# A change to a kernel

A Trainium2 kernel in raw Bass. Each change is traced through the code before it is run; then its result is given, and at the end why.

## The inputs

The reference program's inputs, by name, type and shape:

~~~text
x: float32 [1250, 1024]
src: int32 [20000]
dst: int32 [20000]
edge_type_8: int32 [20000]
L0_gnn_rms_w: float32 [1024]
L0_gnn_W_down: float32 [1024, 256]
L0_gnn_Wl: float32 [256, 256]
L0_gnn_Wr: float32 [256, 256]
L0_gnn_att: float32 [4, 64]
L0_gnn_W_up: float32 [256, 1024]
L1_gnn_W: float32 [1024, 1024]
L1_gnn_a: float32 [1, 2048]
L2_gnn_weight: float32 [8, 1024, 1024]
L2_gnn_root: float32 [1024, 1024]
L2_gnn_bias: float32 [1024]
L2_gnn_w_gate: float32 [2048, 1024]
L2_gnn_b_gate: float32 [1024]
L3_gnn_W: float32 [1024, 1024]
L3_gnn_b: float32 [1024]
~~~

## The kernel

This version passes the check below. Parts that the changes do not touch are left out, as marked.

~~~python
import concourse.bass as bass
from concourse import mybir
from contextlib import ExitStack
F32 = mybir.dt.float32
F32R = mybir.dt.float32r
F16 = mybir.dt.float16
I32 = mybir.dt.int32
ALU = mybir.AluOpType
ACT = mybir.ActivationFunctionType
AX = mybir.AxisListType
P = 128
N = 1250
D = 1024
E = 20000
NT = -(-N // P)
NP = NT * P
TAIL = N - (NT - 1) * P
KD = D // P
HALF = 512
R = 8
HID, H, DH = 256, 4, 64
HK = HID // P
EP = 125
EC = E // EP
SB = 32
NS = NP // SB
CA = EC + NT
# ... lines 28 to 38 left out
QT = 4
QE = QT * P
# ... lines 41 to 43 left out
REC = 3
XB = 4
LN_EPS = 1e-5
class Phase(ExitStack):
    def __init__(self, nc):
        super().__init__()
        self.nc, self.sems = nc, []
        self.callback(self.clear)
    def sem(self, name):
        self.sems.append(self.nc.alloc_semaphore(name))
        return self.sems[-1]
    def clear(self):
        self.nc.clear_and_free_semaphores(self.sems)
        self.nc.all_engine_barrier()
class Count:
    def __init__(self, sem):
        self.sem, self.n = sem, 0
    def up(self, instruction, by=1):
        instruction.then_inc(self.sem, by)
# ... lines 63 to 77 stand in the diff
        self.lo_ready = sem("lo_ready")
        self.used = sem("used")
        self.h_read = sem("h_read")
    def turn(self, pe, ident, b):
        pe.wait_ge(self.h_ready, b + 1)
        for half in range(2):
            if b >= self.deep:
                pe.wait_ge(self.lo_ready, 2 * (b - self.deep) + half + 1)
            for k in range(4):
                last = self.nc.tensor.transpose(self.ps[2 * (b % self.deep) + half][:, k * P:(k + 1) * P],
                                                self.h[:, b % 2, (4 * half + k) * P:(4 * half + k + 1) * P], ident)
            last.then_inc(self.turned, 1)
    def part_hi(self, act, b):
        for half in range(2):
            act.wait_ge(self.turned, 2 * b + half + 1)
            if b >= 2 and half == 0:
                act.wait_ge(self.used, b - 1)
            self.nc.scalar.activation(self.hi[:, b % 2, 4 * half:4 * half + 4, :].rearrange("p k n -> p (k n)"),
                                      self.ps[2 * (b % self.deep) + half][:, :], ACT.Copy).then_inc(self.hi_ready, 1)
    def part_lo(self, dve, b):
        for half in range(2):
            dve.wait_ge(self.hi_ready, 2 * b + half + 1)
            self.nc.vector.tensor_tensor(self.lo[:, b % 2, 4 * half:4 * half + 4, :].rearrange("p k n -> p (k n)"),
                                         self.ps[2 * (b % self.deep) + half][:, :],
                                         self.hi[:, b % 2, 4 * half:4 * half + 4, :].rearrange("p k n -> p (k n)").bitcast(F32),
                                         ALU.subtract).then_inc(self.lo_ready, 1)
    def product(self, pe, b, w_hi, w_lo, banks, width=D, w_ready=None, between=None):
# ... lines 105 to 117 left out
        last.then_inc(self.used, 1)
        return last
class Norm:
    def __init__(self, nc, sb):
        self.nc = nc
        self.parts, self.mv = sb("parts", [P, NT, 2, 6]), sb("mv", [P, NT, 2])
        self.var, self.std = sb("var", [P, NT]), sb("std", [P, NT])
        self.rstd, self.shift = sb("rstd", [P, NT]), sb("shift", [P, NT])
    def begin(self, ctx, tag):
        self.s_var, self.s_std = ctx.sem(tag + "_var"), ctx.sem(tag + "_std")
        self.s_rstd, self.s_ready = ctx.sem(tag + "_rstd"), ctx.sem(tag + "_norm_ready")
    def tile(self, X, b, link):
        self.nc.vector.bn_stats(self.parts[:, b, 0, :], X[:, b, 0:HALF])
        link(self.nc.vector.bn_stats(self.parts[:, b, 1, :], X[:, b, HALF:D]))
        link(self.nc.vector.bn_aggr(self.mv[:, b, :], self.parts[:, b, :, :].rearrange("p a c -> p (a c)")))
    def vector(self, dve):
        self.nc.vector.tensor_scalar_add(self.var[:, :], self.mv[:, :, 1], LN_EPS).then_inc(self.s_var, 1)
        dve.wait_ge(self.s_std, 1)
        self.nc.vector.reciprocal(self.rstd[:, :], self.std[:, :]).then_inc(self.s_rstd, 1)
# ... lines 137 to 142 stand in the diff
        act.wait_ge(self.s_ready, 1)
def act_h(nc, act, ln, X, s, b):
    if b >= 2:
        act.wait_ge(ln.turned, 2 * (b - 2) + 2)
# ... lines 147 to 157 stand in the diff
        self.hi_out = sem("hi_out")
        self.lo_out = sem("lo_out")
    def load(self, sp, ks=range(KD)):
        for k in ks:
            if k >= self.slots:
                sp.wait_ge(self.lo_out, k - self.slots + 1)
            sp.dma_start(self.stage[:, k % self.slots, :], self.dram[k * P:(k + 1) * P, :]).then_inc(self.loaded[k % self.slots], 16)
    def part_hi(self, act, k):
        act.wait_ge(self.loaded[k % self.slots], 16 * (k // self.slots + 1))
        self.nc.scalar.activation(self.hi[:, k, :], self.stage[:, k % self.slots, :], ACT.Copy).then_inc(self.hi_out, 1)
    def part_lo(self, dve, k):
        dve.wait_ge(self.hi_out, k + 1)
        self.nc.vector.tensor_tensor(self.lo[:, k, :], self.stage[:, k % self.slots, :], self.hi[:, k, :].bitcast(F32),
                                     ALU.subtract).then_inc(self.lo_out, 1)
def row_broadcast(dram_row, width):
    return dram_row.rearrange("(a n) -> a n", a=1).to_broadcast([P, width])
def nodes_phase(nc, a, t, cst, X, ps, keep, st):
    with Phase(nc) as ctx:
        def sb(name, shape, dt=F32):
            return ctx.enter_context(nc.sbuf_tensor("e_" + name, shape, dt))
        def sem(name):
            return ctx.sem("e_" + name)
        ident, tri, along16 = cst["ident"], cst["tri"], cst["along16"]
        ln = LayerNormRelu(ctx, nc, "n0", ps, deep=1)
# ... lines 182 to 204 left out
        base16, first = sb("base16", [P, NS], F16), sb("first", [P, 1])
# ... lines 206 to 210 left out
        RING = 6
# ... lines 212 to 222 left out
        s_x = [sem(f"x_in{i}") for i in range(NT)]
        s_w, s_edges, s_rms = sem("w_in"), sem("edges_in"), sem("rms_in")
# ... lines 225 to 231 left out
        s_chain = sem("v_chain")
# ... lines 233 to 242 left out
        WB = 4
        def puts_by(b, step):
            return 4 * b + step + 1
        block = ctx.enter_context(nc.Block())
        @block.sync
        def _(sp):
# ... lines 249 to 251 left out
            for b in range(NT):
                rows = P if b < NT - 1 else TAIL
# ... lines 254 to 267 left out
        def _(pool):
# ... lines 269 to 276 left out
            for g, cs in enumerate(GROUPS):
                n, r, cut = len(cs), g % RING, slice(cs[0], cs[-1] + 1)
# ... lines 279 to 325 left out
        def _(dve):
            chain = Count(s_chain)
            def link(ins):
                chain.up(ins)
                dve.wait_ge(s_chain, chain.n)
# ... lines 331 to 361 left out
                nc.vector.tensor_scalar(keep["last"][:, :], ps[1][:, 65:65 + NS], -1.0, None, ALU.add)
# ... lines 363 to 370 left out
            def rank(g):
                n = (min(3 * g + 3, NS) - 3 * g) * CA
                dve.wait_ge(s_where, g + 1)
                ins = nc.vector.tensor_tensor((acc if g == 0 else prod)[:, 0:n], ps[2 + g % WB][:, 0:n],
# ... lines 375 to 433 left out
            def put(g):
                cs, r = GROUPS[g], g % RING
                n, cut = len(cs), slice(cs[0], cs[-1] + 1)
# ... lines 437 to 460 left out
            for b in range(NT):
                dve.wait_ge(s_x[b], 16)
                st.tile(X, b, link)
# ... lines 464 to 619 left out
def softmax_phase(nc, a, t, cst, ps, keep):
    with Phase(nc) as ctx:
        def sb(name, shape, dt=F32):
            return ctx.enter_context(nc.sbuf_tensor("m_" + name, shape, dt))
        def sem(name):
            return ctx.sem("m_" + name)
        ident, ident16 = cst["ident"], cst["ident16"]
        lsrc, bqs, rst, oh, att, hist = (keep[n] for n in ("lsrc", "bqs", "rst", "oh", "att", "hist"))
        mask = sb("mask", [P, LS, SB], BF16)
        NG, NX, NO, EARLY = 8, 4, 4, 16
# ... lines 630 to 633 left out
        raw, lg, spread = sb("raw", [P, 4 * H]), sb("lg", [P, 4 * H]), sb("spread", [P, 2, 4, H, SB])
# ... lines 635 to 639 left out
        s_rep, s_oht, s_z, s_min = sem("one_hots_turned"), sem("one_hots_out"), sem("targets_spread"), sem("least_taken")
        s_lg, s_v, s_run, s_exp = sem("logits_spread"), sem("logits_turned"), sem("running_max"), sem("exp_done")
        s_pt, s_pto, s_e, s_eo = sem("p_turned"), sem("p_out"), sem("sums_done"), sem("sums_out")
        s_d, s_f, s_scan = sem("rescale_logs"), sem("rescales"), sem("joined")
        s_chain = sem("v_chain")
        rep, zb, vb, pb, eb = ps[0], (ps[1], ps[2]), (ps[3], ps[4]), ps[5], (ps[6], ps[7])
        block = ctx.enter_context(nc.Block())
# ... lines 647 to 702 left out
            def link(ins):
                chain.up(ins)
                dve.wait_ge(s_chain, chain.n)
# ... lines 706 to 800 left out
def up_phase(nc, a, t, cst, X, ps, keep, st):
    with Phase(nc) as ctx:
        def sb(name, shape, dt=F32):
            return ctx.enter_context(nc.sbuf_tensor("u_" + name, shape, dt))
        def sem(name):
            return ctx.sem("u_" + name)
        ident, along16 = cst["ident"], cst["along16"]
        lsrc, bqs, dls, last, hist = keep["lsrc"], keep["bqs"], keep["dls"], keep["last"], keep["hist"]
        NR = 3
# ... lines 810 to 819 left out
        s_w, s_whi, s_wlo, s_tab, s_tab_g = sem("wu_in"), sem("wu_hi_out"), sem("wu_lo_out"), sem("tab_in"), sem("tab_in_g")
        s_norm, s_aT, s_hi, s_lo, s_up, s_xadd = sem("agg_normed"), sem("agg_turned"), sem("agg_hi"), sem("agg_lo"), sem("up_done"), sem("x_added")
        s_one, s_cmm, s_cout = sem("one_hots"), sem("counted"), sem("counts_copied")
        s_out = [sem(f"pairs_out{r}") for r in range(NR)]
        s_chain, s_iota = sem("v_chain"), sem("iota")
        block = ctx.enter_context(nc.Block())
# ... lines 826 to 842 left out
        def _(pool):
            nc.gpsimd.iota(row_i[:, :], pattern=[[1, 1]], base=0, channel_multiplier=1).then_inc(s_iota, 1)
            for s in range(MINE, NS):
                n = nc.gpsimd.value_load(last[0:1, s:s + 1], min_val=0, max_val=LS - 1)
                pool.dma_start(tab[:, s, :], hist[:, bass.ds(n, 1), :].rearrange("p n d -> p (n d)")).then_inc(s_tab_g, 16)
# ... lines 848 to 869 left out
            def link(ins):
                chain.up(ins)
                dve.wait_ge(s_chain, chain.n)
# ... lines 873 to 957 left out
def product_phase(nc, a, t, cst, X, ps, st, tag, weight, finish, keep, new_norm=True):
    with Phase(nc) as ctx:
        ln = LayerNormRelu(ctx, nc, tag, ps, deep=1)
# ... lines 961 to 966 left out
        CHUNKS, HN, WIDE = P // 2, LS // 2, 2 * CW
        CUTS = [(0, CW), (CW, CW)]
        GROUPS = [(c, j) for c in range(CHUNKS) for j in range(len(CUTS))]
        c_in = ctx.enter_context(nc.sbuf_tensor(tag + "_c_in", [P, 3, 2, WIDE], F16))
# ... lines 971 to 973 left out
        block = ctx.enter_context(nc.Block())
# ... lines 975 to 995 left out
        def _(pool):
            f.gpsimd(pool)
# ... lines 998 to 1063 left out
    def __init__(self, nc, ctx, ln, done, ps, X):
        self.nc, self.ln, self.done, self.ps, self.X = nc, ln, done, ps, X
        self.make(ctx)
# ... lines 1067 to 1076 left out
    def scalar(self, act, b):
        pass
    def vector(self, dve, b):
        pass
    def vector_end(self, dve):
        pass
def attention_phase(nc, a, t, cst, X, ps, st, h1, al, ar, keep):
    a_row = a["L1_gnn_a"].rearrange("a n -> (a n)")
    class F(Finish):
        def make(self, ctx):
            def sem(name):
                return ctx.sem("a_" + name)
            self.vec = ctx.enter_context(nc.sbuf_tensor("a_vec", [P, 2 * D], F32))
            self.prod = ctx.enter_context(nc.sbuf_tensor("a_prod", [P, D], F32))
# ... lines 1091 to 1095 left out
        def scalar(self, act, b):
            act.wait_ge(self.ln.used, b + 1)
            for n in range(2):
                last = nc.scalar.activation(h1[:, b, n * HALF:(n + 1) * HALF], self.bank(b, n)[:, :], ACT.Copy)
            last.then_inc(self.done, 1)
# ... lines 1101 to 1117 left out
def neighbour_phase(nc, a, t, cst, X, ps, st, h1, al, ar, dinv, keep):
    with Phase(nc) as ctx:
        def sb(name, shape, dt=F32):
            return ctx.enter_context(nc.sbuf_tensor("q_" + name, shape, dt))
        def sem(name):
            return ctx.sem("q_" + name)
        ident, ones = cst["ident"], cst["ones"]
# ... lines 1125 to 1141 left out
        s_chain, s_u, s_ex, s_pr = sem("v_chain"), sem("u_ready"), sem("ex_ready"), sem("p_ready")
        s_phi, s_plo, s_hhi, s_hlo = sem("p_hi_out"), sem("p_lo_out"), sem("h1_hi_out"), sem("h1_lo_out")
        s_agg, s_neg, s_en, s_x, s_out = sem("agg_done"), sem("neg_ready"), sem("exp_ready"), sem("x_ready"), sem("x_out")
        s_bank, s_listed = sem("banks_read"), sem("listed")
        block = ctx.enter_context(nc.Block())
# ... lines 1147 to 1165 left out
        def _(pool):
            list_puts(nc, pool, t, keep, s_listed, range(PUTS_A1, EC))
# ... lines 1168 to 1209 left out
            def link(ins):
                chain.up(ins)
                dve.wait_ge(s_chain, chain.n)
# ... lines 1213 to 1275 left out
        def _(pe):
# ... lines 1277 to 1286 left out
            for b in range(NT):
# ... lines 1288 to 1292 left out
                for k in range(NT):
# ... lines 1294 to 1298 left out
                    hi, lo = p_hi[:, b % 2, k, :], p_lo[:, b % 2, k, :]
# ... lines 1300 to 1306 left out
def relations_phase(nc, a, t, cst, X, ps, st, keep):
    with Phase(nc) as ctx:
        def sb(name, shape, dt=F32):
            return ctx.enter_context(nc.sbuf_tensor("r_" + name, shape, dt))
        def sem(name):
            return ctx.sem("r_" + name)
        ident, along, bq = cst["ident"], cst["along"], keep["bq"]
# ... lines 1314 to 1317 left out
        WS, YB, GB, CB, HB = 4, 3, 2 * QT, 2, 6
# ... lines 1319 to 1329 left out
        stage = sb("stage", [P, WS, HALF])
        w_hi, w_lo = sb("w_hi", [P, KD, HALF], F32R), sb("w_lo", [P, KD, HALF], F32R)
# ... lines 1332 to 1336 left out
        oh, bias = early[:, :].rearrange("p (u e) -> p u e", e=QE), early[:, :].bitcast(F32)
# ... lines 1338 to 1342 left out
        s_h, s_turned, s_hi, s_lo, s_h2out = sem("h_ready"), sem("h_turned"), sem("hT_hi"), sem("hT_lo"), sem("h2_out")
        s_w, s_whi, s_wlo, s_wfree = [sem(f"w_in{i}") for i in range(WS)], sem("w_hi_out"), sem("w_lo_out"), sem("w_used")
        s_prod, s_yev, s_dev, s_yout = sem("products"), sem("y_copied"), sem("u_or_z_read"), [sem(f"y_out{i}") for i in range(YB)]
        s_meta, s_split, s_bias, s_u0 = sem("list_in"), sem("list_split"), sem("gate_bias_in"), sem("bias_in")
        s_chain = sem("v_chain")
# ... lines 1348 to 1350 left out
        block = ctx.enter_context(nc.Block())
# ... lines 1352 to 1417 left out
        def _(act):
# ... lines 1419 to 1425 left out
            def w_part(n):
                act.wait_ge(s_w[n % WS], 16 * (n // WS + 1))
                if n >= KD:
                    act.wait_ge(s_wfree, n - KD + 1)
                nc.scalar.activation(w_hi[:, n % KD, :], stage[:, n % WS, :], ACT.Copy).then_inc(s_whi, 1)
# ... lines 1431 to 1470 left out
        def _(dve):
            chain = Count(s_chain)
            def link(ins):
                chain.up(ins)
                dve.wait_ge(s_chain, chain.n)
# ... lines 1476 to 1484 left out
            def w_part(n):
                dve.wait_ge(s_whi, n + 1)
                nc.vector.tensor_tensor(w_lo[:, n % KD, :], stage[:, n % WS, :], w_hi[:, n % KD, :].bitcast(F32), ALU.subtract).then_inc(s_wlo, 1)
            def one_hots(i, u):
                cols = slice(i * QT, (i + 1) * QT)
# ... lines 1490 to 1533 left out
            def read(s):
                w, b = divmod(s, NT)
                cut = slice((w % 2) * HALF, (w % 2 + 1) * HALF)
# ... lines 1537 to 1589 left out
        def _(pe):
            def turn(b):
# ... lines 1592 to 1628 left out
            for s in range(SLOTS):
# ... lines 1630 to 1636 left out
                for k in range(KD):
                    if b == 0:
                        pe.wait_ge(s_wlo, w * KD + k + 1)
                    if w == 0 and k % 4 == 0:
                        pe.wait_ge(s_lo, 2 * b + k // 4 + 1)
                    rows = slice(b * P, (b + 1) * P)
                    nc.tensor.matmul(ps[s % 4][:, :], hT_hi[:, k, rows], w_hi[:, k, :], start=(k == 0), stop=False)
                    nc.tensor.matmul(ps[s % 4][:, :], hT_hi[:, k, rows], w_lo[:, k, :], start=False, stop=False)
                    last = nc.tensor.matmul(ps[s % 4][:, :], hT_lo[:, k, rows], w_hi[:, k, :], start=False, stop=(k == KD - 1))
# ... lines 1646 to 1651 left out
                        count(3 * (s - C0) + k // 4)
                if b == NT - 1:
                    pe.wait_ge(s_wfree, (w + 1) * KD)
                    nc.tensor.sem_inc(s_prod, 1)
                else:
                    last.then_inc(s_prod, 1)
                if 0 <= 3 * (s - C0) + 2 < NQ:
# ... lines 1659 to 1693 stand in the diff
                        w.part_hi(act, k)
                for n in range(2):
                    if b == 0:
                        w.part_hi(act, n)
# ... lines 1698 to 1707 stand in the diff
            def link(ins_):
                chain.up(ins_)
                dve.wait_ge(s_chain, chain.n)
# ... lines 1711 to 1755 stand in the diff
                    turn(b + 1)
                if b >= 2:
                    pe.wait_ge(s_z, b - 1)
                for k in range(KD):
                    if b == 0:
# ... lines 1761 to 1912 stand in the diff
        pads, along_i = ctx.enter_context(nc.sbuf_tensor("cst_pads", [P, LT, REC], I32)), ctx.enter_context(nc.sbuf_tensor("cst_along", [P, P], I32))
        block = ctx.enter_context(nc.Block())
        @block.sync
        def _(sp):
            sp.wait_ge(s_pads, 3)
            sp.dma_start(t["list"].rearrange("(p t) w -> p (t w)", p=P), pads[:, :, :].rearrange("p t w -> p (t w)")).then_inc(s_filled, 16)
            sp.wait_ge(s_filled, 16)
        @block.gpsimd
        def _(pool):
            nc.gpsimd.iota(pads[:, :, :], pattern=[[0, LT], [0, REC]], base=0, channel_multiplier=R).then_inc(s_pads, 1)
            nc.gpsimd.memset(cst["ident"][:, :], 0.0).then_inc(s_set, 1)
# ... lines 1924 to 1935 left out
        def _(dve):
            nc.vector.memset(cst["ones"][:, :], 1.0)
            nc.vector.memset(cst["ones16"][:, :], 1.0)
            dve.wait_ge(s_sel, 2)
            nc.vector.tensor_copy(cst["ident16"][:, :], cst["ident"][:, :])
            nc.vector.tensor_copy(cst["along"][:, :], along_i[:, :])
def gnn_kernel(nc, a, out, stop=None):
    t = {"xl": nc.dram_tensor("t_xl", [NP, XL], F32, kind="Internal").ap(),
         "xr": nc.dram_tensor("t_xr", [NP, 2 * HID], F32, kind="Internal").ap(),
         "list": nc.dram_tensor("t_list", [LT * P, REC], I32, kind="Internal").ap(),
         "inv": nc.dram_tensor("t_inv", [NP * R, 1], F32, kind="Internal").ap(),
         "y0": nc.dram_tensor("t_y0", [NP * R, HALF], F32, kind="Internal").ap(),
         "y1": nc.dram_tensor("t_y1", [NP * R, HALF], F32, kind="Internal").ap(),
         "counts": nc.dram_tensor("t_counts", [NP, NP], F32, kind="Internal").ap(),
         "tiles": nc.dram_tensor("t_tiles", [LS, P * CW], F16, kind="Internal").ap()}
    for n in ("x2", "x3", "h2", "zx"):
        t[n] = nc.dram_tensor("t_" + n, [NP, D], F32, kind="Internal").ap()
    with Phase(nc) as ctx:
        def sb(name, shape, dt=F32):
            return ctx.enter_context(nc.sbuf_tensor(name, shape, dt))
# ... lines 1956 to 1961 stand in the diff
        st = Norm(nc, sb)
        keep = {"bq": sb("bq", [P, NQ], I32), "sel": sb("sel", [P, 2, NS], F16)}
        with nc.sbuf_tensor("rec", [P, EC, REC], I32) as rec, nc.sbuf_tensor("cell", [P, EC], I32) as cell:
            keep["rec"], keep["cell"] = rec, cell
            with ExitStack() as lists:
                def listed(name, shape, dt=F32):
                    return lists.enter_context(nc.sbuf_tensor(name, shape, dt))
# ... lines 1969 to 1971 left out
                keep["dls16"] = listed("dls16", [P, LS], F16)
                keep["oh"], keep["last"] = listed("oh", [P, LS, SB], F16), listed("last", [P, NS], I32)
                nodes_phase(nc, a, t, cst, X, ps, keep, st)
                keep["hist"] = listed("hist", [P, LS, HD])
                softmax_phase(nc, a, t, cst, ps, keep)
                up_phase(nc, a, t, cst, X, ps, keep, st)
            with nc.sbuf_tensor("h1", [P, NT, D], F32) as h1:
# ... lines 1979 to 1987 stand in the diff
    import numpy as _np
    import concourse.bacc as _bacc
    from concourse import mybir as _mybir
    from concourse.bass_utils import run_bass_kernel_spmd as _run
    nc = _bacc.Bacc("TRN2", target_bir_lowering=False, num_devices=1)
    arrays, args = {}, {}
    for name in _INS:
        x = _np.ascontiguousarray(inputs[name])
        arrays[f"in_{name}_dram"] = x
        args[name] = nc.dram_tensor(f"in_{name}_dram", x.shape, _mybir.dt.from_np(x.dtype), kind="ExternalInput").ap()
    out = nc.dram_tensor("out_0_dram", (N, D), _mybir.dt.float32, kind="ExternalOutput").ap()
# ... lines 1999 to 2001 left out
~~~

## The check

Each version is built for the chip and then run in the instruction-level simulator with its race detector on. The run must end, and the outputs must be finite and agree with the reference within bounds. A version can fail by a data race, a semaphore race, a deadlock, NaN or inf, wrong values, a read of memory that it has not written, or a refusal by the build. The simulator fills memory that was never written with NaN and refuses most reads of bytes that still belong to an earlier tile. The race detector takes semaphore waits and drains, with what follows from them, as order. Queue order serves between TensorE's matmuls and transposes, except in the row-tile case below; on another engine it does not order a compute instruction's write after an earlier compute instruction's read, whatever the distance. It also counts as data races, when nothing orders them, two engines on one PSUM bank and 32-partition quadrant, reads included; two matmuls from different row tiles of one tiling mode into one bank and quadrant; and two Pool instructions in which different Q7 cores both read or both write the same 16 partitions, the cores being counted from each operand's start partition. A wait on an engine's compute instruction covers its earlier compute instructions. Most reads of SBUF or PSUM bytes last written under another tensor's name are refused, padding included.

## Change 1, to the kernel above

~~~diff
--- before.py
+++ after.py
@@ -63,15 +63,14 @@
         self.n += by
         return self.n
 class LayerNormRelu:
-    def __init__(self, ctx, nc, tag, ps, deep=2):
+    def __init__(self, ctx, nc, tag, ps, deep=2, bufs=None):
         def sem(name):
             return ctx.sem(f"{tag}_{name}")
         def sb(name, shape, dt):
             return ctx.enter_context(nc.sbuf_tensor(f"{tag}_{name}", shape, dt))
         self.nc, self.ps, self.deep = nc, ps, deep
-        self.h = sb("h", [P, 2, D], F32)
-        self.hi = sb("hi", [P, 2, KD, P], F32R)
-        self.lo = sb("lo", [P, 2, KD, P], F32R)
+        self.h, self.hi, self.lo = bufs if bufs is not None else (
+            sb("h", [P, 2, D], F32), sb("hi", [P, 2, KD, P], F32R), sb("lo", [P, 2, KD, P], F32R))
         self.h_ready = sem("h_ready")
         self.turned = sem("turned")
         self.hi_ready = sem("hi_ready")
@@ -137,6 +136,17 @@
         dve.wait_ge(self.s_rstd, 1)
         self.nc.vector.scalar_tensor_tensor(out=self.shift[:, :], in0=self.mv[:, :, 0], scalar=-1.0, in1=self.rstd[:, :],
                                             op0=ALU.mult, op1=ALU.mult).then_inc(self.s_ready, 1)
+    def part_var(self, cols):
+        self.nc.vector.tensor_scalar_add(self.var[:, cols], self.mv[:, cols, 1], LN_EPS).then_inc(self.s_var, 1)
+    def part_vector(self, dve, cols, i):
+        dve.wait_ge(self.s_std, i + 1)
+        self.nc.vector.reciprocal(self.rstd[:, cols], self.std[:, cols]).then_inc(self.s_rstd, 1)
+        dve.wait_ge(self.s_rstd, i + 1)
+        self.nc.vector.scalar_tensor_tensor(out=self.shift[:, cols], in0=self.mv[:, cols, 0], scalar=-1.0, in1=self.rstd[:, cols],
+                                            op0=ALU.mult, op1=ALU.mult).then_inc(self.s_ready, 1)
+    def part_scalar(self, act, cols, i):
+        act.wait_ge(self.s_var, i + 1)
+        self.nc.scalar.activation(self.std[:, cols], self.var[:, cols], ACT.Sqrt).then_inc(self.s_std, 1)
     def scalar(self, act):
         act.wait_ge(self.s_var, 1)
         self.nc.scalar.activation(self.std[:, :], self.var[:, :], ACT.Sqrt).then_inc(self.s_std, 1)
@@ -147,11 +157,11 @@
     nc.scalar.activation(ln.h[:, b % 2, :], X[:, b, :], ACT.Relu, bias=s.shift[:, b:b + 1],
                          scale=s.rstd[:, b:b + 1]).then_inc(ln.h_ready, 1)
 class Weights:
-    def __init__(self, ctx, nc, tag, dram, width=D, slots=4):
+    def __init__(self, ctx, nc, tag, dram, width=D, slots=4, stage=None):
         def sem(name):
             return ctx.sem(f"{tag}_{name}")
         self.nc, self.dram, self.slots = nc, dram, slots
-        self.stage = ctx.enter_context(nc.sbuf_tensor(f"{tag}_stage", [P, slots, width], F32))
+        self.stage = ctx.enter_context(nc.sbuf_tensor(f"{tag}_stage", [P, slots, width], F32)) if stage is None else stage
         self.hi = ctx.enter_context(nc.sbuf_tensor(f"{tag}_hi", [P, KD, width], F32R))
         self.lo = ctx.enter_context(nc.sbuf_tensor(f"{tag}_lo", [P, KD, width], F32R))
         self.loaded = [sem(f"loaded{i}") for i in range(slots)]
@@ -1659,35 +1669,113 @@
                     count(3 * (s - C0) + 2)
                 for n in quads_at(2 * s + 1):
                     sums(n)
-def gate_phase(nc, a, t, cst, X, ps, st):
+def tail_phase(nc, a, t, cst, X, x_at, ps, st, dinv, out):
     with Phase(nc) as ctx:
         def sb(name, shape, dt=F32):
             return ctx.enter_context(nc.sbuf_tensor("z_" + name, shape, dt))
+        def at_next():
+            return -(-nc.sbuf_base // 32) * 32
+        def placed(name, shape, dt, offset):
+            return nc.alloc_sbuf_tensor_at("z_" + name, shape, dt, offset=offset)
         def sem(name):
             return ctx.sem("z_" + name)
-        w = Weights(ctx, nc, "zw", a["L2_gnn_w_gate"][0:D, :])
+        ident = cst["ident"]
+        st.begin(ctx, "l3s")
+        stage = sb("stage", [P, 4, D])
+        wa_hi, wa_lo = sb("wa_hi", [P, KD, HALF], F32R), sb("wa_lo", [P, KD, HALF], F32R)
+        h = sb("h", [P, 2, D])
         hi, lo = sb("hi", [P, 2, KD, P], F32R), sb("lo", [P, 2, KD, P], F32R)
-        th = sb("th", [P, 2, D])
+        w_at = at_next()
+        w = Weights(ctx, nc, "zw", a["L2_gnn_w_gate"][0:D, :], stage=stage)
+        in_at = at_next()
         ins = {n: sb(n, [P, 2, D]) for n in ("zx", "h2", "x2")}
+        sb("behind", [P, 2 * NP - 2 * D])
+        ROW = 4 * D
+        wb_hi, wb_lo = placed("wb_hi", [P, KD, HALF], F32R, w_at), placed("wb_lo", [P, KD, HALF], F32R, w_at + 4 * ROW)
+        y_lo, y_hi = placed("y_lo", [P, NT, D], F32R, in_at - 8 * ROW), placed("y_hi", [P, NT, D], F32R, x_at)
+        v, bias = ins["h2"], stage[:, 0, :]
+        c_first = placed("c", [P, 2, NP], F32R, in_at + 4 * ROW)
+        ln = LayerNormRelu(ctx, nc, "l3", ps, bufs=(h, hi, lo))
         arrived = [sem("in0"), sem("in1")]
         s_turn, s_hi, s_lo, s_mm, s_th, s_z, s_x, s_out = (sem(n) for n in (
-            "turned", "hi_out", "lo_out", "product_done", "tanh_ready", "z_ready", "x_ready", "x_out"))
+            "turned", "hi_out", "lo_out", "product_done", "tanh_ready", "z_ready", "x_ready", "x3_out"))
+        s_in, s_wturn, s_whi, s_wlo, s_bias = [sem(f"w_in{o}") for o in range(KD)], sem("w_turned"), sem("w_hi_out"), sem("w_lo_out"), sem("bias_in")
+        s_done, s_v, s_yhi, s_ylo = sem("l_read"), sem("v_ready"), sem("y_hi_out"), sem("y_lo_out")
+        s_c, s_x3 = [sem(f"c_in{k}") for k in range(NT)], [sem("x3_in0"), sem("x3_in1")]
+        s_sums, s_add, s_final = sem("sums_done"), sem("x_added"), sem("out")
         s_chain = sem("v_chain")
+        EARLY, LATE = slice(0, 8), slice(8, NT)
+        def counts(k):
+            if k < 2:
+                return c_first[:, k, :]
+            room = (wa_hi, wa_lo, wb_hi)[(k - 2) // 3]
+            return room[:, :, :].rearrange("p k n -> p (k n)")[:, (k - 2) % 3 * NP:((k - 2) % 3 + 1) * NP]
+        def group(g):
+            if g < KD:
+                o, n, whi, wlo = g // 2, g % 2, wa_hi, wa_lo
+            else:
+                o, n, whi, wlo = 4 + g % 4, (g - KD) // 4, wb_hi, wb_lo
+            where = (slice(None), slice(4 * n, 4 * n + 4), slice(o % 4 * P, (o % 4 + 1) * P))
+            return o, n, whi[where], wlo[where]
+        def w_bank(g):
+            return ps[2 + g % 2] if g < KD else ps[5 + g % 2]
         block = ctx.enter_context(nc.Block())
         @block.sync
         def _(sp):
+            def l_row(o):
+                if o < 4:
+                    sp.wait_ge(w.lo_out, 4 + o + 1)
+                else:
+                    sp.wait_ge(s_wturn, 2 * (o - 4) + 2)
+                sp.dma_start(stage[:, o % 4, :], a["L3_gnn_W"][o * P:(o + 1) * P, :]).then_inc(s_in[o], 16)
             w.load(sp)
             for b in range(NT):
+                if b == 2:
+                    for o in range(4):
+                        l_row(o)
                 if b >= 2:
                     sp.wait_ge(s_x, b - 1)
                 for n in ins:
                     sp.dma_start(ins[n][:, b % 2, :], t[n][b * P:(b + 1) * P, :]).then_inc(arrived[b % 2], 16)
+                if b in (5, 7, 9):
+                    l_row((b + 3) // 2)
+            l_row(7)
             for b in range(NT):
                 sp.wait_ge(s_x, b + 1)
                 sp.dma_start(t["x3"][b * P:(b + 1) * P, :], X[:, b, :]).then_inc(s_out, 16)
+            sp.wait_ge(s_wturn, 2 * KD)
+            sp.dma_start(bias, row_broadcast(a["L3_gnn_b"], D)).then_inc(s_bias, 16)
             sp.wait_ge(s_out, 16 * NT)
+            sp.wait_ge(ln.turned, 2 * NT)
+            for b in range(NT + 1):
+                if b < NT:
+                    if b >= 2:
+                        sp.wait_ge(s_final, 16 * (b - 1))
+                    sp.dma_start(h[:, b % 2, :], t["x3"][b * P:(b + 1) * P, :]).then_inc(s_x3[b % 2], 16)
+                if b >= 1:
+                    q = b - 1
+                    rows = P if q < NT - 1 else TAIL
+                    sp.wait_ge(s_add, q + 1)
+                    sp.dma_start(out[q * P:q * P + rows, :], h[0:rows, q % 2, :]).then_inc(s_final, 16)
+            sp.wait_ge(s_final, 16 * NT)
+        @block.gpsimd
+        def _(pool):
+            for k in range(NT):
+                if k == 0:
+                    pool.wait_ge(s_x, NT)
+                if k == 2:
+                    pool.wait_ge(ln.used, NT)
+                pool.dma_start(counts(k), t["counts"][k * P:(k + 1) * P, :]).then_inc(s_c[k], 16)
         @block.scalar
         def _(act):
+            def w_part(g):
+                act.wait_ge(s_wturn, g + 1)
+                nc.scalar.activation(group(g)[2], w_bank(g)[:, :].rearrange("p (k n) -> p k n", n=P), ACT.Copy).then_inc(s_whi, 1)
+            def y_part(c):
+                act.wait_ge(s_v, c + 1)
+                if c == 0:
+                    act.wait_ge(s_out, 16 * NT)
+                nc.scalar.activation(y_hi[:, c, :], v[:, c % 2, :], ACT.Copy).then_inc(s_yhi, 1)
             for b in range(NT):
                 if b == 1:
                     for k in range(2, KD):
@@ -1698,10 +1786,29 @@
                     act.wait_ge(s_turn, 2 * b + n + 1)
                     if b >= 2 and n == 0:
                         act.wait_ge(s_mm, b - 1)
-                    nc.scalar.activation(hi[:, b % 2, 4 * n:4 * n + 4, :].rearrange("p k n -> p (k n)"), ps[2 * (b % 2) + n][:, :], ACT.Copy).then_inc(s_hi, 1)
+                    nc.scalar.activation(hi[:, b % 2, 4 * n:4 * n + 4, :].rearrange("p k n -> p (k n)"), ps[n][:, :], ACT.Copy).then_inc(s_hi, 1)
+                nc.scalar.activation(X[:, b, :], X[:, b, :], ACT.Tanh).then_inc(s_th, 1)
                 if b >= 2:
-                    act.wait_ge(s_x, b - 1)
-                nc.scalar.activation(th[:, b % 2, :], X[:, b, :], ACT.Tanh).then_inc(s_th, 1)
+                    w_part(b - 2)
+            st.part_scalar(act, EARLY, 0)
+            act_h(nc, act, ln, X, st, 0)
+            act_h(nc, act, ln, X, st, 1)
+            act.wait_ge(s_mm, NT - 1)
+            ln.part_hi(act, 0)
+            for g in range(KD, 2 * KD):
+                w_part(g)
+            for b in range(1, NT):
+                if b == 3:
+                    st.part_scalar(act, LATE, 1)
+                if b + 1 < NT:
+                    act_h(nc, act, ln, X, st, b + 1)
+                if b == 1:
+                    act.wait_ge(s_mm, NT)
+                ln.part_hi(act, b)
+                if b >= 2:
+                    y_part(b - 2)
+            y_part(NT - 2)
+            y_part(NT - 1)
         @block.vector
         def _(dve):
             chain = Count(s_chain)
@@ -1711,45 +1818,122 @@
             def lows(b):
                 for n in range(2):
                     dve.wait_ge(s_hi, 2 * b + n + 1)
-                    nc.vector.tensor_tensor(lo[:, b % 2, 4 * n:4 * n + 4, :].rearrange("p k n -> p (k n)"), ps[2 * (b % 2) + n][:, :],
+                    nc.vector.tensor_tensor(lo[:, b % 2, 4 * n:4 * n + 4, :].rearrange("p k n -> p (k n)"), ps[n][:, :],
                                             hi[:, b % 2, 4 * n:4 * n + 4, :].rearrange("p k n -> p (k n)").bitcast(F32), ALU.subtract).then_inc(s_lo, 1)
-            for b in range(NT + 1):
+            def w_part(g):
+                dve.wait_ge(s_whi, g + 1)
+                nc.vector.tensor_tensor(group(g)[3], w_bank(g)[:, :].rearrange("p (k n) -> p k n", n=P), group(g)[2].bitcast(F32), ALU.subtract).then_inc(s_wlo, 1)
+            def z(c):
+                u = c % 2
+                dve.wait_ge(arrived[u], 48 * (c // 2 + 1))
+                dve.wait_ge(s_mm, c + 1)
+                for n in range(2):
+                    cut = slice(n * HALF, (n + 1) * HALF)
+                    last = nc.vector.tensor_tensor(ins["zx"][:, u, cut], ps[4 + 2 * u + n][:, :], ins["zx"][:, u, cut], ALU.add)
+                last.then_inc(s_z, 1)
+            def mix(c, step):
+                zx, h2, x2 = (ins[n][:, c % 2, :] for n in ("zx", "h2", "x2"))
+                if step == 0:
+                    dve.wait_ge(s_th, c + 1)
+                    nc.vector.tensor_tensor(X[:, c, :], X[:, c, :], h2, ALU.subtract).then_inc(s_chain, 1)
+                if step == 1:
+                    dve.wait_ge(s_z, c + 1)
+                    dve.wait_ge(s_chain, chain.n)
+                    nc.vector.tensor_tensor(X[:, c, :], X[:, c, :], zx, ALU.mult).then_inc(s_chain, 1)
+                if step == 2:
+                    nc.vector.tensor_tensor(x2, x2, h2, ALU.add).then_inc(s_chain, 1)
+                if step < 3:
+                    chain.n += 1
+                else:
+                    dve.wait_ge(s_chain, chain.n)
+                    nc.vector.tensor_tensor(X[:, c, :], x2, X[:, c, :], ALU.add).then_inc(s_x, 1)
+            def stats(c):
+                dve.wait_ge(s_x, c + 1)
+                st.tile(X, c, link)
+            def finish(c):
+                dve.wait_ge(ln.used, c + 1)
+                for n in range(2):
+                    cut = slice(n * HALF, (n + 1) * HALF)
+                    last = nc.vector.tensor_tensor(v[:, c % 2, cut], ps[4 + 2 * (c % 2) + n][:, :], bias[:, cut], ALU.add)
+                last.then_inc(s_done, 1)
+                dve.wait_ge(s_done, c + 1)
+                nc.vector.tensor_scalar(v[:, c % 2, :], v[:, c % 2, :], dinv[:, c:c + 1], None, ALU.mult).then_inc(s_v, 1)
+            def y_part(c):
+                dve.wait_ge(s_yhi, c + 1)
+                nc.vector.tensor_tensor(y_lo[:, c, :], v[:, c % 2, :], y_hi[:, c, :].bitcast(F32), ALU.subtract).then_inc(s_ylo, 1)
+            for b in range(NT):
                 if b == 0:
                     w.part_lo(dve, 0)
                     w.part_lo(dve, 1)
-                if b < NT:
-                    lows(b)
+                lows(b)
                 if b == 0:
                     for k in range(2, KD):
                         w.part_lo(dve, k)
+                if b >= 2:
+                    w_part(b - 2)
                 if b >= 1:
-                    c = b - 1
-                    u = c % 2
-                    zx, h2, x2 = (ins[n][:, u, :] for n in ("zx", "h2", "x2"))
-                    dve.wait_ge(arrived[u], 48 * (c // 2 + 1))
-                    dve.wait_ge(s_mm, c + 1)
-                    for n in range(2):
-                        cut = slice(n * HALF, (n + 1) * HALF)
-                        last = nc.vector.tensor_tensor(zx[:, cut], ps[4 + 2 * u + n][:, :], zx[:, cut], ALU.add)
-                    chain.up(last)
-                    dve.wait_ge(s_chain, chain.n)
-                    nc.vector.sem_inc(s_z, 1)
-                    dve.wait_ge(s_th, c + 1)
-                    link(nc.vector.tensor_tensor(th[:, u, :], th[:, u, :], h2, ALU.subtract))
-                    link(nc.vector.tensor_tensor(th[:, u, :], th[:, u, :], zx, ALU.mult))
-                    link(nc.vector.tensor_tensor(x2, x2, h2, ALU.add))
-                    nc.vector.tensor_tensor(X[:, c, :], x2, th[:, u, :], ALU.add).then_inc(s_x, 1)
-                    dve.wait_ge(s_x, b)
-                    st.tile(X, c, link)
+                    z(b - 1)
+                    for step in range(4):
+                        mix(b - 1, step)
+                    stats(b - 1)
+                if b == EARLY.stop:
+                    st.part_var(EARLY)
+                    st.part_vector(dve, EARLY, 0)
+            ln.part_lo(dve, 0)
+            z(NT - 1)
+            for g in range(KD, 2 * KD):
+                w_part(g)
+                if (g - KD) % 2 == 0:
+                    mix(NT - 1, (g - KD) // 2)
+            ln.part_lo(dve, 1)
+            stats(NT - 1)
+            st.part_var(LATE)
+            dve.wait_ge(s_bias, 16)
+            for b in range(2, NT + 2):
+                if b == 4:
+                    st.part_vector(dve, LATE, 1)
+                if b < NT:
+                    ln.part_lo(dve, b)
+                finish(b - 2)
+                if b >= 3:
+                    y_part(b - 3)
+            y_part(NT - 1)
+            for b in range(NT):
+                dve.wait_ge(s_x3[b % 2], 16 * (b // 2 + 1))
+                dve.wait_ge(s_sums, b + 1)
+                for n in range(2):
+                    cut = slice(n * HALF, (n + 1) * HALF)
+                    last = nc.vector.scalar_tensor_tensor(out=h[:, b % 2, cut], in0=ps[2 * (b % 4) + n][:, :], scalar=dinv[:, b:b + 1],
+                                                          in1=h[:, b % 2, cut], op0=ALU.mult, op1=ALU.add)
+                last.then_inc(s_add, 1)
         @block.tensor
         def _(pe):
             def turn(b):
                 for n in range(2):
-                    if b >= 2:
-                        pe.wait_ge(s_lo, 2 * (b - 2) + n + 1)
+                    if b >= 1:
+                        pe.wait_ge(s_lo, 2 * (b - 1) + n + 1)
                     for k in range(4):
-                        last = nc.tensor.transpose(ps[2 * (b % 2) + n][:, k * P:(k + 1) * P], X[:, b, (4 * n + k) * P:(4 * n + k + 1) * P], cst["ident"][:, :])
+                        last = nc.tensor.transpose(ps[n][:, k * P:(k + 1) * P], X[:, b, (4 * n + k) * P:(4 * n + k + 1) * P], ident[:, :])
                     last.then_inc(s_turn, 1)
+            def w_turn(g):
+                o, n = group(g)[0:2]
+                pe.wait_ge(s_in[o], 16)
+                if g >= 2:
+                    pe.wait_ge(s_wlo, g - 1)
+                for k in range(4):
+                    last = nc.tensor.transpose(w_bank(g)[:, k * P:(k + 1) * P], stage[:, o % 4, (4 * n + k) * P:(4 * n + k + 1) * P], ident[:, :])
+                last.then_inc(s_wturn, 1)
+            def half_step(b, k, n):
+                whi, wlo = ((wa_hi, wa_lo), (wb_hi, wb_lo))[n]
+                for x_, w_, first, end in ((hi, whi, k == 0, False), (hi, wlo, False, False), (lo, whi, False, k == KD - 1)):
+                    last = nc.tensor.matmul(ps[4 + 2 * (b % 2) + n][:, :], x_[:, b % 2, k, :], w_[:, k, :], start=first, stop=end)
+                return last
+            def spread(b, k):
+                for y, first, end in ((y_hi, k == 0, False), (y_lo, False, k == NT - 1)):
+                    for n in range(2):
+                        last = nc.tensor.matmul(ps[2 * (b % 4) + n][:, :], counts(k)[:, b * P:(b + 1) * P], y[:, k, n * HALF:(n + 1) * HALF], start=first, stop=end)
+                if k == NT - 1:
+                    last.then_inc(s_sums, 1)
             turn(0)
             for b in range(NT):
                 if b + 1 < NT:
@@ -1761,152 +1945,51 @@
                         pe.wait_ge(w.lo_out, k + 1)
                     if k % 4 == 0:
                         pe.wait_ge(s_lo, 2 * b + k // 4 + 1)
-                    for x_, w_, f, e in ((hi, w.hi, k == 0, False), (hi, w.lo, False, False), (lo, w.hi, False, k == KD - 1)):
+                    for x_, w_, first, end in ((hi, w.hi, k == 0, False), (hi, w.lo, False, False), (lo, w.hi, False, k == KD - 1)):
                         for n in range(2):
-                            last = nc.tensor.matmul(ps[4 + 2 * (b % 2) + n][:, :], x_[:, b % 2, k, :], w_[:, k, n * HALF:(n + 1) * HALF], start=f, stop=e)
+                            last = nc.tensor.matmul(ps[4 + 2 * (b % 2) + n][:, :], x_[:, b % 2, k, :], w_[:, k, n * HALF:(n + 1) * HALF], start=first, stop=end)
+                    if k == 3 and 1 <= b <= KD:
+                        w_turn(b - 1)
+                    if b == NT - 1 and k in (5, 6):
+                        pe.wait_ge(s_wlo, KD)
+                        ln.turn(pe, ident[:, :], k - 5)
                 last.then_inc(s_mm, 1)
-def linear_phase(nc, a, t, cst, X, ps, st, dinv):
-    with Phase(nc) as ctx:
-        def sb(name, shape, dt=F32):
-            return ctx.enter_context(nc.sbuf_tensor("l_" + name, shape, dt))
-        def sem(name):
-            return ctx.sem("l_" + name)
-        ln = LayerNormRelu(ctx, nc, "l3", ps)
-        st.begin(ctx, "l3s")
-        stage = sb("stage", [P, KD, D])
-        w_hi, w_lo = sb("w_hi", [P, KD, D], F32R), sb("w_lo", [P, KD, D], F32R)
-        bias = sb("bias", [P, D])
-        s_in, s_bias = [sem(f"w_in{o}") for o in range(KD)], sem("bias_in")
-        s_turn, s_hi, s_lo, s_done, s_chain = sem("w_turned"), sem("w_hi_out"), sem("w_lo_out"), sem("read"), sem("v_chain")
-        block = ctx.enter_context(nc.Block())
-        @block.sync
-        def _(sp):
-            for o in range(KD):
-                sp.dma_start(stage[:, o, :], a["L3_gnn_W"][o * P:(o + 1) * P, :]).then_inc(s_in[o], 16)
-            sp.dma_start(bias[:, :], row_broadcast(a["L3_gnn_b"], D)).then_inc(s_bias, 16)
-        @block.scalar
-        def _(act):
-            st.scalar(act)
-            act_h(nc, act, ln, X, st, 0)
-            act_h(nc, act, ln, X, st, 1)
-            for g in range(2 * KD):
-                o, n = g // 2, g % 2
-                if g == 2:
-                    ln.part_hi(act, 0)
-                act.wait_ge(s_turn, g + 1)
-                nc.scalar.activation(w_hi[:, 4 * n:4 * n + 4, o * P:(o + 1) * P], ps[4 + g % 4][:, :].rearrange("p (k n) -> p k n", n=P), ACT.Copy).then_inc(s_hi, 1)
-            for b in range(NT):
-                if b >= 1:
-                    if b + 1 < NT:
-                        act_h(nc, act, ln, X, st, b + 1)
-                    ln.part_hi(act, b)
-        @block.vector
-        def _(dve):
-            st.vector(dve)
-            for g in range(2 * KD):
-                o, n = g // 2, g % 2
-                if g == 2:
-                    ln.part_lo(dve, 0)
-                dve.wait_ge(s_hi, g + 1)
-                nc.vector.tensor_tensor(w_lo[:, 4 * n:4 * n + 4, o * P:(o + 1) * P], ps[4 + g % 4][:, :].rearrange("p (k n) -> p k n", n=P),
-                                        w_hi[:, 4 * n:4 * n + 4, o * P:(o + 1) * P].bitcast(F32), ALU.subtract).then_inc(s_lo, 1)
-            dve.wait_ge(s_bias, 16)
-            for b in range(NT + 1):
-                if 1 <= b < NT:
-                    ln.part_lo(dve, b)
-                if b >= 1:
-                    c = b - 1
-                    dve.wait_ge(ln.used, c + 1)
-                    for n in range(2):
-                        cut = slice(n * HALF, (n + 1) * HALF)
-                        last = nc.vector.tensor_tensor(X[:, c, cut], ps[4 + 2 * (c % 2) + n][:, :], bias[:, cut], ALU.add)
-                    last.then_inc(s_done, 1)
-                    dve.wait_ge(s_done, c + 1)
-                    nc.vector.tensor_scalar(X[:, c, :], X[:, c, :], dinv[:, c:c + 1], None, ALU.mult).then_inc(s_chain, 1)
-            dve.wait_ge(s_chain, NT)
-        @block.tensor
-        def _(pe):
-            ln.turn(pe, cst["ident"][:, :], 0)
-            ln.turn(pe, cst["ident"][:, :], 1)
-            for g in range(2 * KD):
-                o, n = g // 2, g % 2
-                pe.wait_ge(s_in[o], 16)
-                if g >= 4:
-                    pe.wait_ge(s_lo, g - 3)
-                for k in range(4):
-                    last = nc.tensor.transpose(ps[4 + g % 4][:, k * P:(k + 1) * P], stage[:, o, (4 * n + k) * P:(4 * n + k + 1) * P], cst["ident"][:, :])
-                last.then_inc(s_turn, 1)
-            pe.wait_ge(s_lo, 2 * KD)
-            for b in range(NT):
-                if 1 <= b and b + 1 < NT:
-                    ln.turn(pe, cst["ident"][:, :], b + 1)
+            pe.wait_ge(s_z, NT - 1)
+            for k in range(KD):
+                if k % 4 == 0:
+                    pe.wait_ge(ln.lo_ready, k // 4 + 1)
+                half_step(0, k, 0)
+                if k == 1:
+                    pe.wait_ge(s_z, NT)
+                w_turn(KD + k)
+            for k in range(KD):
+                if k % 4 == 0:
+                    pe.wait_ge(s_wlo, KD + k + 4)
+                last = half_step(0, k, 1)
+            last.then_inc(ln.used, 1)
+            for b in range(1, NT):
+                if b + 1 < NT:
+                    ln.turn(pe, ident[:, :], b + 1)
                 if b >= 2:
                     pe.wait_ge(s_done, b - 1)
-                ln.product(pe, b, w_hi, w_lo, [ps[4 + 2 * (b % 2)], ps[5 + 2 * (b % 2)]])
-def spread_phase(nc, a, t, cst, X, ps, dinv, out):
-    with Phase(nc) as ctx:
-        def sb(name, shape, dt=F32):
-            return ctx.enter_context(nc.sbuf_tensor("f_" + name, shape, dt))
-        def sem(name):
-            return ctx.sem("f_" + name)
-        c = sb("c", [P, NT, NP], F32R)
-        y_hi, y_lo = sb("y_hi", [P, NT, D], F32R), sb("y_lo", [P, NT, D], F32R)
-        x3 = sb("x3", [P, 2, D])
-        s_c = [sem(f"c_in{k}") for k in range(NT)]
-        s_hi, s_lo = sem("y_hi_out"), sem("y_lo_out")
-        s_x, s_mm, s_add, s_out = [sem("x_in0"), sem("x_in1")], sem("sums_done"), sem("x_added"), sem("out")
-        block = ctx.enter_context(nc.Block())
-        @block.gpsimd
-        def _(pool):
-            for k in range(NT):
-                pool.dma_start(c[:, k, :], t["counts"][k * P:(k + 1) * P, :]).then_inc(s_c[k], 16)
-        @block.scalar
-        def _(act):
-            for k in range(NT):
-                nc.scalar.activation(y_hi[:, k, :], X[:, k, :], ACT.Copy).then_inc(s_hi, 1)
-        @block.sync
-        def _(sp):
-            for b in range(NT + 1):
-                if b < NT:
-                    if b >= 2:
-                        sp.wait_ge(s_out, 16 * (b - 1))
-                    sp.dma_start(x3[:, b % 2, :], t["x3"][b * P:(b + 1) * P, :]).then_inc(s_x[b % 2], 16)
-                if b >= 1:
-                    q = b - 1
-                    rows = P if q < NT - 1 else TAIL
-                    sp.wait_ge(s_add, q + 1)
-                    sp.dma_start(out[q * P:q * P + rows, :], x3[0:rows, q % 2, :]).then_inc(s_out, 16)
-            sp.wait_ge(s_out, 16 * NT)
-        @block.vector
-        def _(dve):
-            for k in range(NT):
-                dve.wait_ge(s_hi, k + 1)
-                nc.vector.tensor_tensor(y_lo[:, k, :], X[:, k, :], y_hi[:, k, :].bitcast(F32), ALU.subtract).then_inc(s_lo, 1)
-            for b in range(NT):
-                dve.wait_ge(s_x[b % 2], 16 * (b // 2 + 1))
-                dve.wait_ge(s_mm, b + 1)
-                for n in range(2):
-                    cut = slice(n * HALF, (n + 1) * HALF)
-                    last = nc.vector.scalar_tensor_tensor(out=x3[:, b % 2, cut], in0=ps[2 * (b % 4) + n][:, :], scalar=dinv[:, b:b + 1],
-                                                          in1=x3[:, b % 2, cut], op0=ALU.mult, op1=ALU.add)
-                last.then_inc(s_add, 1)
-        @block.tensor
-        def _(pe):
-            def step(b, k):
-                for y, f, e in ((y_hi, k == 0, False), (y_lo, False, k == NT - 1)):
-                    for n in range(2):
-                        last = nc.tensor.matmul(ps[2 * (b % 4) + n][:, :], c[:, k, b * P:(b + 1) * P], y[:, k, n * HALF:(n + 1) * HALF], start=f, stop=e)
-                if k == NT - 1:
-                    last.then_inc(s_mm, 1)
-            for k in range(NT):
-                pe.wait_ge(s_c[k], 16)
-                pe.wait_ge(s_lo, k + 1)
-                for b in range(4):
-                    step(b, k)
+                for k in range(KD):
+                    if k % 4 == 0:
+                        pe.wait_ge(ln.lo_ready, 2 * b + k // 4 + 1)
+                    half_step(b, k, 0)
+                    last = half_step(b, k, 1)
+                last.then_inc(ln.used, 1)
+            for first, ks in ((0, range(2)), (2, range(2)), (0, range(2, NT))):
+                for k in ks:
+                    pe.wait_ge(s_c[k], 16)
+                    pe.wait_ge(s_ylo, k + 1)
+                    for b in range(first, 4 if k >= 2 else first + 2):
+                        if b >= 2 and k == 0:
+                            pe.wait_ge(s_done, NT - 3 + b)
+                        spread(b, k)
             for b in range(4, NT):
                 pe.wait_ge(s_add, b - 3)
                 for k in range(NT):
-                    step(b, k)
+                    spread(b, k)
 def constants(nc, cst, t):
     with Phase(nc) as ctx:
         s_set, s_sel, s_pads, s_filled = (ctx.sem(n) for n in ("cst_set", "cst_selected", "pads_ready", "list_filled"))
@@ -1956,6 +2039,7 @@
         ps = [ctx.enter_context(nc.psum_tensor(f"bank{i}", [P, HALF], F32)) for i in range(8)]
         cst = {"ident": sb("ident", [P, P]), "tri": sb("tri", [P, CA], F16), "ident16": sb("ident16", [P, P], F16), "along": sb("along", [P, P]),
                "ones": sb("ones", [P, 2]), "ones16": sb("ones16", [P, 2], F16)}
+        x_at = -(-nc.sbuf_base // 32) * 32
         X = sb("x", [P, NT, D])
         al, ar, dinv = sb("al", [P, NT]), sb("ar", [P, NT]), sb("dinv", [P, NT])
         constants(nc, cst, t)
@@ -1979,9 +2063,7 @@
                 attention_phase(nc, a, t, cst, X, ps, st, h1, al, ar, keep)
             neighbour_phase(nc, a, t, cst, X, ps, st, h1, al, ar, dinv, keep)
         relations_phase(nc, a, t, cst, X, ps, st, keep)
-        gate_phase(nc, a, t, cst, X, ps, st)
-        linear_phase(nc, a, t, cst, X, ps, st, dinv)
-        spread_phase(nc, a, t, cst, X, ps, dinv, out)
+        tail_phase(nc, a, t, cst, X, x_at, ps, st, dinv, out)
 _INS = ["x", "src", "dst", "edge_type_8", "L0_gnn_rms_w", "L0_gnn_W_down", "L0_gnn_Wl", "L0_gnn_Wr", "L0_gnn_att", "L0_gnn_W_up",
         "L1_gnn_W", "L1_gnn_a", "L2_gnn_weight", "L2_gnn_root", "L2_gnn_bias", "L2_gnn_w_gate", "L2_gnn_b_gate", "L3_gnn_W", "L3_gnn_b"]
 def kernel(**inputs):
~~~

### Trace

**Step 1. Inventory, in diff order.**
- `LayerNormRelu` takes `bufs` in place of its own h/hi/lo.
- `Norm` gains `part_var`, `part_vector`, `part_scalar` on column ranges. They touch var, std, rstd, shift, and s_var, s_std, s_rstd, s_ready.
- `Weights` takes an outside `stage`.
- `gate_phase`, `linear_phase` and `spread_phase` become `tail_phase`. It adds overlays wb_hi, wb_lo, y_lo, y_hi and c_first, with v in h2 and bias in stage row 0.
- SP: `l_row`, the x3 stores, bias, x3 reloads, out. Pool: loads of the counts.
- ACT: in-place Tanh on X, `w_part`, part_scalar, act_h, part_hi, y_part.
- DVE: z, mix, stats, w_part, finish, y_part and the final add.
- PE: turn in banks 0–1, w_turn in banks 2–3 then 5–6, half_step in 4–7, and spread in all eight.
- `gnn_kernel`: `x_at` and the call.

**Step 2. Space and overlays.** Per partition: stage 16384, wa 32768, h/hi/lo 24576, w.hi/w.lo 65536, ins 24576, behind 2048, together 165888. X adds 40960, giving 206848. The constants are about 1696 (CA = 170), al/ar/dinv about 192, Norm about 832, and sel 160. That is 209728 before `bq`, whose NQ is not printed. The about 208 KiB that the Trainium skill's SBUF page calls usable leaves about 3,100 bytes for bq. That would allow NQ up to about 775, while the printed loop serves three quads per slot, so a refusal is not shown.
wb_hi covers w_at to +16 KiB and wb_lo the next 16 KiB, both inside w.hi. y_lo runs from in_at−32 KiB for 40 KiB, over w.lo and zx. h2 starts at in_at+8 KiB and stays free for v. c_first takes 10240 bytes, exactly x2 plus `behind`. Counts 2–4, 5–7 and 8–9 use wa_hi, wa_lo and wb_hi, at most 3840 of 4096 columns. Each is written under the name it is read by. The counts DMA to F32R is issued from Pool, where a casting DMA is allowed.

**Step 3. Gate loop, banks 0–1.** `turn(b)` waits for `s_lo` at 2(b-1)+n+1, so turn(1), half 0, waits for 1. That increment is DVE's read of ps[0], itself after ACT's through `s_hi`. ACT overwrites hi[b%2] after `s_mm` b-1. Tanh overwrites X[b] only after `act.wait_ge(s_turn, 2*b + n + 1)` with n = 1. No conflict here.

**Step 4. mix and SP.** mix step 0 raises s_chain, step 1 waits for it, step 2 writes x2 only, and step 3 waits for both increments. SP reloads ins[b%2] after s_x b-1, covering all three reads. `l_row(0)` waits for w.lo_out 5, the last reader of slot 0 (k = 4). `l_row(4)` waits for s_wturn 2, reached at PE b = 2, while SP sits at b = 5. l_row(7) needs 8, reached at PE b = 8. SP does not stall for ever.

**Step 5. Early weight groups.** w_turn(g) runs at PE b = g+1 and needs s_wlo g-1, raised by DVE at b = g. For g = 7, PE is at 8 and the needed w_part(5) at DVE 7. At b = 9, k = 5, `ln.turn` waits for s_wlo 8, and s_lo 20 was met at k = 4, so banks 0–3 are free. Progress holds.

**Step 6. The split norm.** DVE at b = 8 runs `st.part_var(EARLY)` and then `part_vector`: wait s_std 1, reciprocal into rstd[0:8], wait s_rstd 1, shift[0:8], then `.then_inc(self.s_ready, 1)`. ACT runs:
`act.wait_ge(self.s_var, i + 1)`, then Sqrt with `.then_inc(self.s_std, 1)`, then directly `act_h(nc, act, ln, X, st, 0)`.
Does ACT wait for s_ready anywhere? The old `scalar` ends in `act.wait_ge(self.s_ready, 1)`, but `part_scalar` is printed whole and has no such wait. `act_h` has only `if b >= 2: act.wait_ge(ln.turned, ...)` before the activation with `bias=s.shift[:, b:b + 1], scale=s.rstd[:, b:b + 1]`. For b = 0 and 1 there is no wait at all.
So ACT's reads of rstd[:, 0] and shift[:, 0] follow only its own Sqrt issue. DVE's reciprocal starts after that Sqrt completes, and shift comes later still. Nothing orders DVE's writes before ACT's reads. Engines run in parallel and are ordered only by semaphores, so this is a read/write race on SBUF. Norm is shared with earlier phases, so the bytes hold finite old statistics rather than NaN.

**Step 7. The late half.** At b = 3 ACT runs part_scalar(LATE, 1), again with no s_ready. act_h(8) comes at b = 7 and waits for turned 14. The work of intervening blocks may order it after the shift: ACT's y_part(2) at b = 4 waits for s_v 3, which DVE raises at its own b = 4 after part_vector(LATE) in queue order, and part_vector's instructions precede finish(2). A wait on an engine's compute instruction covers its earlier compute instructions, so LATE is ordered. The fault is confined to EARLY.

**Step 8. Late weight groups and bank 5.** `w_bank(g)` gives ps[5] for g = 8, 10, 12, 14 and ps[6] for the odd groups. w_turn(8) follows s_z 9 and w_turn(9) follows s_z 10, so z's reads are closed. w_turn(15) waits for s_wlo 14, meaning groups up to 13 are read. The next loop is
`pe.wait_ge(s_wlo, KD + k + 4)`, which is 12 at k = 0, then `half_step(0, 0, 1)` into ps[4 + 0 + 1] = ps[5] with start set. Group 14 is in ps[5], and its last reader raises s_wlo to 15. The value 16 is awaited only at k = 4, after twelve matmuls into ps[5]. ACT's and DVE's reads of group 14 are therefore unordered with those writes: a second race, on one bank in all four quadrants, that may also corrupt the weights.

**Step 9. The rest.** y_part(0) overwrites X[0] after s_v 1, which follows act_h(0), PE and DVE's statistics, and after s_out 160 for the stores. The c_first loads wait for s_x 10, whose step 3 was the last read of x2. Counts 2 onward wait for ln.used 10, after the products read wa and wb. The final spread into banks 4–7 waits for s_done 9 and 10. SP's h reload waits for ln.turned 20. None of these adds a fault.

**Step 10. Forecast.** No build refusal or deadlock is shown. Two races stand. The first met is ACT reading rstd and shift for block 0 with no wait for s_ready, which no schedule orders. The bank 5 overwrite of group 14 comes next. Wrong values could follow, but the detector should report a data race first.

Verdict before the run: it fails with a data race (chance of passing: 3 in 100).

### Result

The version failed with a data race.

~~~text
RaceCondition: Single-core race (core 0)
WRITE(rstd) without proper synchronization with prior op READ(rstd) which is Activation instruction #1878, but this WRITE is only synchronized with Activation instructions through #1877.
Prior Instruction I-33208 : ACT Activation out=[dt.float32@z_h_set:[[2048, 128], [1, 1024]]] in=[dt.float32@x_set:[[10240, 128], [1, 1024]], dt.float32@shift_set:[[10, 128], [1, 1]], dt.float32@rstd_set:[[10, 128], [1, 1]], 0] func=ActivationFunctionType.Relu  update:S[l3_h_ready]++1
Current Instruction I-33529 : DVE Reciprocal wait:S[l3s_std]>=1 out=[dt.float32@rstd_set:[[10, 128], [1, 8]]] in=[dt.float32@std_set:[[10, 128], [1, 8]]]  update:S[l3s_rstd]++1
~~~

## Trying a fix

Step 6 found it: the unsynchronized READ of rstd is Activation #1878 (I-33208), updating l3_h_ready; the eight-column Reciprocal (I-33529) waits on l3s_std, covering ACT only through #1877. Missing is a wait for s_ready. Step 8's bank 5 and a similar unordered reuse of v are mended too.

~~~diff
--- before.py
+++ after.py
@@ -1792,4 +1792,5 @@
                     w_part(b - 2)
             st.part_scalar(act, EARLY, 0)
+            act.wait_ge(st.s_ready, 1)
             act_h(nc, act, ln, X, st, 0)
             act_h(nc, act, ln, X, st, 1)
@@ -1853,4 +1854,6 @@
             def finish(c):
                 dve.wait_ge(ln.used, c + 1)
+                if c >= 2:
+                    dve.wait_ge(s_ylo, c - 1)
                 for n in range(2):
                     cut = slice(n * HALF, (n + 1) * HALF)
@@ -1965,5 +1968,5 @@
             for k in range(KD):
                 if k % 4 == 0:
-                    pe.wait_ge(s_wlo, KD + k + 4)
+                    pe.wait_ge(s_wlo, 2 * KD)
                 last = half_step(0, k, 1)
             last.then_inc(ln.used, 1)
~~~

ACT now reads statistics after shift. A wait inside part_scalar would deadlock: LATE's s_ready follows part_lo(3), which needs ACT's next part_hi. s_wlo 16 closes bank 5; s_ylo c-1 orders y_part(c-2)'s read of v before finish(c) overwrites it, on one queue. Every awaited increment is issued without needing the waiter. The remaining risk is another hidden race among the overlays. Chance of passing: 83 in 100.

The patched version passed the check.

The run confirms that the reported race is gone and that no deadlock or further fault met the check; nothing was run on a chip. It does not prove the bank 5 and `v` hunks singly. The patch cures the fault. It orders a little more than is needed: 15 would do for bank 5, and for c = 2 the `s_rstd` wait already gave the order. LATE needs no mend.

## Why change 1 failed

The deciding rule is that a cross-engine read must be ordered after its producer by a wait, on the producer itself or on something that follows it; the Trainium skill's architecture page says engines run in parallel and synchronize only through semaphores. Before the change, the last line of `scalar`, `act.wait_ge(self.s_ready, 1)`, protected `act_h` in `linear_phase`. A chip would be harmed too: ACT can normalize block 0 with old statistics (not run).

The trace in hindsight. The trace's forecast was right, and step 6 decided it. One statement is false. Step 10, "Two races stand": by the code there are three. `finish(c)` for c >= 3 writes `v[:, c % 2, :]` after DVE's own `y_part(c - 2)` read it, and in the failing version no wait covers that read. For c = 2 the wait for `s_rstd` 2 in `part_vector(dve, LATE, 1)`, met by a DVE instruction issued after `y_part(0)`, covers it. Queue order does not serve there under the check.

Step 8's second race recounts correctly: `s_wlo` 14, then 12, can leave group 14 in `ps[5]` unread. The patched version closes both, with `2 * KD` and `s_ylo`. Neither the message nor the passing run shows either of these races by itself. Step 2's space doubt is settled, since the version was built and simulated.

To carry over. When a whole-width helper is split into part helpers, list every wait the old one ended with, here `s_ready`, and find each again, or another wait that gives the same order, before the first consumer. When a buffer is used in rotation, also check its overwrite against the same engine's earlier read.
